# A change to a kernel

A Trainium2 kernel in raw Bass. Each change is traced through the code before it is run; then its result is given, and at the end why.

## The inputs

From the reference program:

~~~python
kernel_name = 'mk_perceiver_d1_seqx_r4_4e488f'
~~~

The reference program's inputs, by name, type and shape:

~~~text
x: float32 [64, 32, 256]
ctx_768: float32 [64, 257, 192]
mask_BxS_bf1: bool [64, 32]
mask_BxS2_bf1: bool [64, 257]
L0_xattn_Wq: float32 [256, 128]
L0_xattn_Wk: float32 [192, 128]
L0_xattn_Wv: float32 [192, 256]
L0_xattn_W_film_in: float32 [256, 512]
L0_xattn_b_film_in: float32 [512]
L0_xattn_W_film_out: float32 [256, 512]
L0_xattn_b_film_out: float32 [512]
L0_xattn_g_norm_in: float32 [256]
L0_xattn_b_norm_in: float32 [256]
L0_xattn_g_norm_out: float32 [256]
L0_xattn_b_norm_out: float32 [256]
L0_xattn_g_ffn: float32 [256]
L0_xattn_b_ffn: float32 [256]
L0_xattn_W1: float32 [256, 1024]
L0_xattn_b1: float32 [1024]
L0_xattn_W2: float32 [1024, 256]
L0_xattn_b2: float32 [256]
L0_xattn_log_dt: float32 [256]
L0_xattn_A_re: float32 [256, 64]
L0_xattn_A_im: float32 [256, 64]
L0_xattn_C_re: float32 [256, 64]
L0_xattn_C_im: float32 [256, 64]
L0_xattn_D_skip: float32 [256]
L0_xattn_mod_gate: float32 []
L0_attn_wq: float32 [256, 256]
L0_attn_wk: float32 [256, 256]
L0_attn_wv: float32 [256, 256]
L0_attn_wo: float32 [256, 256]
L0_ffn_w1: float32 [8, 256, 128]
L0_ffn_b1: float32 [8, 128]
L0_ffn_w2: float32 [8, 128, 256]
L0_ffn_b2: float32 [8, 256]
L0_ffn_centroids: float32 [8, 256]
L0_ffn_w_route: float32 [8, 256]
~~~

## The kernel

This version passes the check below. Parts that the changes do not touch are left out, as marked.

~~~python
from contextlib import ExitStack
import numpy as np
import concourse.bass as bass
from concourse import mybir
from concourse.alu_op_type import AluOpType as ALU
F32 = mybir.dt.float32
I32 = mybir.dt.int32
U8 = mybir.dt.uint8
ACT = mybir.ActivationFunctionType
AXX = mybir.AxisListType.X
ET = mybir.EngineType
NB, T, D = 64, 32, 256
G, DV = 257, 192
H, DH = 4, 32
TOPK, NS = 32, 64
HID, NE = 1024, 8
BT = 128 // T
NT = NB // BT
# ... lines 19 to 30 left out
class Tile:
    def __init__(self, base, c):
        self.base, self.c, self.p = base, c, c % 2
        self.static = isinstance(base, int)
        self.n = base + c
    def count(self, per, more):
        if self.static:
            v = per * (self.base + self.c) + more
            return v if v > 0 else None
        return self.base * per + (per * self.c + more)
    def half(self, per, more):
        if self.static:
            v = per * ((self.base + self.c) // 2) + more
            return v if v > 0 else None
        return self.base * (per // 2) + (per * (self.c // 2) + more)
def wait(eng, sem, value):
    if value is not None:
        eng.wait_ge(sem, value)
# ... lines 49 to 52 left out
def build(nc, d, out):
    with ExitStack() as ctx:
# ... lines 55 to 63 left out
        ident = sb("ident", [128, 128])
        sel = sb("sel", [128, T])
        block_mask = sb("block_mask", [128, BT, T])
        wq = sb("wq", [128, 2, 128])
        wk_pad = sb("wk_pad", [128, H, DV])
        film1 = sb("film1", [128, 4 * D])
        film2 = sb("film2", [65, 4 * D])
        w1 = sb("w1", [128, 2, HID])
        expw = sb("expw", [128, NPOW, D])
        w2 = expw[:, 0:HID // 128, :]
        b1 = sb("b1", [128, HID // 128])
# ... lines 75 to 77 left out
        qk_w = sb("qk_w", [128, 2, D])
        wv_w = sb("wv_w", [128, 2, D])
        wo_w = sb("wo_w", [128, 2, D])
        route = sb("route", [128, 2, 2 * NE])
        e_w1 = sb("e_w1", [128, 2, HID])
        e_w2 = expw[:, HID // 128:HID // 128 + NE, :]
        e_b1 = sb("e_b1", [128, NE])
# ... lines 85 to 92 left out
        ctx_l = [sb(f"ctx_l{i}", [128, DV]) for i in range(2)]
# ... lines 94 to 108 left out
        xln = [sb(f"xln{i}", [128, D]) for i in range(2)]
        xhat = [sb(f"xhat{i}", [128, D]) for i in range(2)]
        xT = sb("xT", [128, D])
        qT = sb("qT", [128, 128])
        qk1 = sb("qk1", [128, BT, H, T])
# ... lines 114 to 116 left out
        am = sb("am", [128, G])
        qk2 = sb("qk2", [65, BT, H, T])
# ... lines 119 to 154 left out
        xT3 = over("ang", D)
        act2 = over("ang", NE, 128)
# ... lines 157 to 188 left out
        var_x = sb("var_x", [128, 2, NT])
# ... lines 190 to 196 left out
        bffn = sb("bffn", [128, 2])
        b1raw = sb("b1raw", [128, HID // 128])
        awq = e_w1[:, 0, 0:2 * D].rearrange("p (a b) -> p a b", a=2)
        awk = e_w1[:, 0, 2 * D:4 * D].rearrange("p (a b) -> p a b", a=2)
        wvT = e_w1[:, 1, 0:2 * DV].rearrange("p (a b) -> p a b", a=2)
        cent = sb("cent", [NE, D])
        cent2 = ang[0:NE, 0, :]
        cent_s = sb("cent_s", [NE, 1])
        cent_r = sb("cent_r", [NE, 1])
        vm8 = sb("vm8", [NB, G], U8)
        valid = flat["ang"][0:NB, D:D + G]
        vm = sb("vm", [NB, G])
# ... lines 209 to 211 left out
        S = [pb("S0"), pb("S1")]
        PA = pb("PA")
        B0, B1 = pb("B0"), pb("B1")
        C0 = pb("C0")
        D0, D1 = pb("D0"), pb("D1")
        names = ("ld_w ld_film ld_s4 ld_cent ld_any scratch_out wk_zero chain_v chain_a chain_g chain_p "
                 "bnx_done rsx_done ldx setup_dt setup_ang setup_mul setup_exp setup_turn setup_red setup_sin setup_prod kt_mm kt_sb kf_mm kf_sb "
                 "film_mm film_sb b1_mm w1_sb b1_sb ld_w2 qkw_mm qkw_sb cent_ss cent_rs cent_n cent_t setup_v ones_set tm_ready "
                 "xln_v xT_mm xT_a qT_mm qT_a qk_mm qk_a sc_mm mr1_v nmax_v exp_a prob_v rsum_v wsel_g am_mm am_a amT_mm amT_a z_mm z_v zT_mm zT_a "
                 "fin_mm xf_v fwd_mm had_v inv_mm y_a y_mm xt_v st0_v rs0_g xtb_g hn_v hT_mm hT_a w1a_mm w1b_mm ga_a gb_a h2_mm xt2_v st1_v rs1_g "
                 "xb_g x1_v st2_v rs2_g xl2_v xT2_mm xT2_a v_mm v_a s_mm nmaxc_v pc_a pt_v r_mm r_a o2_mm x2_v st3_v rs3_g inorm_g "
                 "xl3_v xT3_mm xT3_a lg_mm dots_a nbest_v ed_a gate_v gT_mm gT_a e1a_mm e1b_mm g2a_a g2b_a eo_mm acc_v fin_v bn_v av_v").split()
# ... lines 224 to 227 left out
        st_out = [sem("st_out0"), sem("st_out1")]
        LD_CENT, LD_S4, LD_FILM, LD_W, LD_W2 = 16 * 13, 16 * 14, 16 * 8, 16 * 17, 16 * 3
# ... lines 230 to 235 stand in the diff
            with nc.Fori(0, LOOPS - 1, 2, engines=(engine,)) as base:
                for n in range(2):
                    step(*tiles(base, LOOP0 + n))
            for n in range(LOOP0 + LOOPS, NT + 3):
                step(*tiles(0, n))
        block = ctx.enter_context(nc.Block())
        @block.sync
        def _(sp):
# ... lines 244 to 248 left out
            load(ident[:, :], d["ident"], "ld_cent")
            load(cent[:, :], d["cent"], "ld_cent")
            load(sel[:, :], d["sel"], "ld_cent")
            load(wq[:, :, :], d["Wq"], "ld_cent")
            for h in range(H):
                load(tm8[T * h:T * h + T, :], d["tmaskT"], "ld_cent")
            sp.wait_ge(s["wk_zero"], 1)
            for h in range(H):
                load(wk_pad[DH * h:DH * h + DH, h, :], d["WkT"][DH * h:DH * h + DH, :], "ld_cent")
# ... lines 258 to 267 left out
            load(mask_dram.rearrange("a (b g) -> (a b) g", b=BT), vm[:, :], "scratch_out")
# ... lines 269 to 271 left out
            late_loads = [
# ... lines 273 to 277 left out
                (w1[:, :, :], d["W1"], "ld_w"), (b1raw[:, :], d["b1"], "ld_w"), (gffn[:, :], d["g_ffn"], "ld_w"), (bffn[:, :], d["b_ffn"], "ld_w"),
# ... lines 279 to 283 left out
            def step(a, b, c, dd):
                if a:
                    wait(sp, s["z_v"], a.count(1, -1))
                    at = ld_ctx[a.p]
                    sp.dma_start(ctx_t1[a.p][:, :, :], d["ctxT1"][a.n]).then_inc(at, 16)
                    sp.dma_start(ctx_t2[a.p][0:64, :, :], d["ctxT2"][a.n]).then_inc(at, 16)
                    sp.dma_start(ctx_t2[a.p][64:65, :, :], mask_dram[a.n].rearrange("(o b g) -> o b g", o=1, b=BT)).then_inc(at, 16)
                    sp.dma_start(ctx_n[a.p][:, :, :, :], d["ctx_n"][a.n]).then_inc(at, 16)
                    for k in range(BT):
                        sp.dma_start(ctx_l[a.p][T * k:T * k + T, :], d["ctx_l"][a.n, k].broadcast_to([T, DV])).then_inc(at, 16)
                if dd:
                    wait(sp, s["fin_v"], dd.count(1, 1))
                    sp.dma_start(out[dd.n], out_sb[dd.p][:, :]).then_inc(st_out[dd.p], 16)
# ... lines 297 to 312 left out
            for p in range(2):
                sp.wait_ge(st_out[p], 16 * NT // 2)
        N_CTX = 16 * (4 + BT)
        @block.gpsimd
        def _(pool):
# ... lines 318 to 341 left out
            nc.gpsimd.memset(wk_pad[:, :, :], 0.0).then_inc(s["wk_zero"], 1)
            pool.wait_ge(s["wk_zero"], 1)
            nc.gpsimd.memset(qk2[64:65, :, :, :], 1.0).then_inc(s["ones_set"], 1)
# ... lines 345 to 380 left out
            def step(a, b, c, dd):
                def weights(t, q):
                    wait_apart(pool, chains["tm"], t.count(1, 1), passed_g)
                    wait_apart(pool, s["rsum_v"], t.count(2, q + 1), passed_g)
                    wait_apart(pool, s["am_mm"], t.count(1, 0), passed_g)
                    for k in (2 * q, 2 * q + 1):
                        nc.gpsimd.tensor_scalar(wsel[:, k, :], sel[:, :], rsum_row[:, k:k + 1], tm_tile[:, k:k + 1], ALU.mult, ALU.mult).then_inc(s["wsel_g"], 1)
                if b:
                    weights(b, 1)
                if a:
                    wait_apart(pool, s["wsel_g"], a.count(4, 0), passed_g)
                    nc.gpsimd.tensor_copy(tm_tile[:, :], text_m[:, bass.ds(a.n * BT, BT)]).then_inc(chains["tm"], 1)
                if c:
                    wait_apart(pool, s["x1_v"], c.count(1, 0), passed_g)
                    nc.gpsimd.tensor_tensor(xb_c[:, :], x_all[:, c.n, :], bout[:, :], ALU.add).then_inc(s["xb_g"], 1)
                    norm(1, c)
                    norm(2, c)
                if b:
                    norm(0, b)
                    nc.gpsimd.tensor_tensor(xt_b[:, :], xt[:, :], b2[:, :], ALU.add).then_inc(s["xtb_g"], 1)
                if c:
                    norm(3, c)
                    length(c)
                if a:
                    weights(a, 0)
            step(*tiles(0, 0))
            pool.wait_ge(s["kf_sb"], 1)
            pool.wait_ge(s["ld_w"], LD_W)
            run(ET.Pool, step)
        @block.scalar
        def _(act):
            A = nc.scalar.activation
            def copy(dst, src, done):
                A(dst, src, ACT.Copy).then_inc(s[done], 1)
            def gelus(dst, half, bank, bias, mm, done, tile):
                wait(act, s[mm], tile.count(1, 1))
# ... lines 417 to 446 stand in the diff
                    wait(act, s["nbest_v"], one(dd))
                    A(e_d[:, :], logit[:, :], ACT.Exp, bias=nbest[:, :]).then_inc(s["ed_a"], 1)
                if b:
# ... lines 450 to 465 stand in the diff
                    wait(act, s["v_mm"], one(c))
                    A(xmT[:, :], C0[:, D:2 * D], ACT.Copy)
                    copy(v_c[:, :], C0[:, 0:D], "v_a")
                if b:
                    wait(act, s["inv_mm"], one(b))
                    copy(yb[:, :], B0[:, D:2 * D], "y_a")
                if c:
                    wait(act, s["nmaxc_v"], one(c))
                    A(p_c[:, :], C0[:, D:D + T], ACT.Exp, bias=nmax_c[:, :], accum_out=sum_c[:, :]).then_inc(s["pc_a"], 1)
                if dd:
                    gelus(act2, 1, D0, e_b1, "e1b_mm", "g2b_a", dd)
# ... lines 477 to 485 stand in the diff
            A(logdt[:, :], logdt[:, :], ACT.Exp).then_inc(s["setup_dt"], 1)
            act.wait_ge(s["setup_ang"], 1)
            for j, power in enumerate(WEXP):
                A(ang[:, j, :], s4a[:, 1, :], ACT.Copy, scale=float(power)).then_inc(s["setup_mul"], 1)
            act.wait_ge(s["setup_mul"], NPOW)
            A(ang[:, NPOW:NPOW + NP, :], ang[:, 0:NP, :], ACT.Identity, scale=1 / TWO_PI, bias=phase[:, 0:1])
            A(ang[:, NPOW + NP:2 * NPOW, :], ang[:, NP:NPOW, :], ACT.Identity, scale=1 / TWO_PI, bias=phase[:, 1:2]).then_inc(s["setup_turn"], 1)
# ... lines 493 to 498 stand in the diff
            A(ang[:, NP:NPOW, :], ang[:, NP:NPOW, :], ACT.Sin, bias=phase[:, 3:4]).then_inc(s["setup_sin"], 1)
            act.wait_ge(s["kt_mm"], 1)
            copy(kern_t[:, :], D1[0:T, 0:D], "kt_sb")
            act.wait_ge(s["kf_mm"], 1)
            for k in range(2):
                A(kern_f[:, k, :], D1[:, k * D:(k + 1) * D], ACT.Copy)
            copy(kern_f[:, 2, :], D0[:, 0:D], "kf_sb")
            run(ET.Activation, step)
        @block.vector
        def _(dve):
# ... lines 509 to 515 left out
            for t in range(NT):
# ... lines 517 to 522 left out
            V.tensor_scalar(vm[:, :], valid, MASKED, -MASKED, ALU.mult, ALU.add)
# ... lines 524 to 526 left out
            link(V.tensor_tensor(cent2[:, :], cent[:, :], cent[:, :], ALU.mult))
# ... lines 528 to 533 left out
            V.scalar_tensor_tensor(text_m[:, :], text_m[:, :], 1.0 / H, anyb[:, :], ALU.mult, ALU.mult).then_inc(s["tm_ready"], 1)
            dve.wait_ge(s["rsx_done"], 1)
            def setup_late():
                dve.wait_ge(s["setup_turn"], 1)
                turn = ang[:, NPOW:2 * NPOW, :]
                link(V.tensor_scalar(turn, turn, MAGIC, -MAGIC, ALU.add, ALU.add))
                link(V.scalar_tensor_tensor(ang[:, 0:NPOW, :], turn, -PI_HI, ang[:, 0:NPOW, :], ALU.mult, ALU.add))
# ... lines 541 to 554 left out
                V.scalar_tensor_tensor(film2[r, D:2 * D], brow[r, D:2 * D], mgate[r, :], brow2[r, D:2 * D], ALU.mult, ALU.add)
                V.tensor_scalar(film2[r, 2 * D:3 * D], brow[r, 2 * D:3 * D], mgate[r, :], 1.0, ALU.mult, ALU.add)
# ... lines 557 to 562 left out
                V.tensor_scalar(s4c[lo, 0, :], expw[lo, 1, :], -1.0, None, ALU.add)
                V.tensor_scalar(s4c[hi, 0, :], expw[hi, NPOW - 1, :], -1.0, None, ALU.add)
# ... lines 565 to 576 left out
                tt(t2, t2, t3, ALU.add)
                link(tt(t4, t4, t5, ALU.add))
# ... lines 579 to 583 left out
                tt(t1, t1, t3, ALU.add)
# ... lines 585 to 588 left out
                wide = lambda v, n: v.rearrange("p (o b) -> p o b", o=1).broadcast_to([128, n, D])
                tt(uu[:, 0, :], expw[:, 0, :], t1, ALU.mult)
                tt(uu[:, 1:4, :], expw[:, 8:11, :], wide(t1, 3), ALU.mult)
                link(tt(expw[:, 11:15, :], expw[:, 11:15, :], wide(t3, 4), ALU.mult))
                link(tt(uu[:, :, :], uu[:, :, :], expw[:, 11:15, :], ALU.add))
                for k in range(4):
                    ins = tt(ang[:, 8 * k:8 * k + 8, :], expw[:, 0:8, :], uu[:, k, :].rearrange("p (o b) -> p o b", o=1).broadcast_to([128, 8, D]), ALU.mult)
                ins.then_inc(s["setup_prod"], 1)
                dve.wait_ge(s["b1_mm"], 1)
                V.tensor_tensor(b1[:, :], S[0][:, 0:HID // 128], b1raw[:, :], ALU.add)
                for k in range(2):
                    V.tensor_scalar(w1[:, k, :], w1[:, k, :], gffn[:, k:k + 1], None, ALU.mult)
                dve.wait_ge(s["qkw_mm"], 1)
                V.tensor_scalar(qk_w[:, :, :].rearrange("p a b -> p (a b)"), C0[:, :], 0.25, None, ALU.mult).then_inc(s["b1_sb"], 1)
                dve.wait_ge(s["cent_rs"], 1)
                link(V.tensor_scalar(cent_r[:, :], cent_r[:, :], 1e12, None, ALU.min))
                V.tensor_scalar(cent[:, :], cent[:, :], cent_r[:, :], None, ALU.mult).then_inc(s["cent_n"], 1)
                dve.wait_ge(s["cent_t"], 1)
                V.tensor_copy(route[:, :, NE:2 * NE], S[1][:, 0:2 * NE].rearrange("p (a b) -> p a b", a=2)).then_inc(s["qkw_sb"], 1)
                dve.wait_ge(s["kf_sb"], 1)
            def stats(k, src, tile, done):
                V.bn_stats(bn[k][:, :], src).then_inc(chains[f"bn{k}"], 1)
                wait_apart(dve, chains[f"bn{k}"], tile.count(1, 1), passed_v)
                V.bn_aggr(mv[k][:, :], bn[k][:, :]).then_inc(s[done], 1)
            def norm_input(t):
# ... lines 614 to 621 stand in the diff
                        V.max(top[:, 2 * q + k, 0:8], S[k][:, 0:G]).then_inc(chains["top"], 1)
                    wait(dve, chains["top"], a.count(16, TOP_AT[q][0] + 2))
                    V.tensor_scalar(nmax[:, 2 * q:2 * q + 2], top[:, 2 * q:2 * q + 2, 0], -SCALE, None, ALU.mult).then_inc(s["nmax_v"], 1)
                def take(a, q):
# ... lines 626 to 637 stand in the diff
                def probs(a, q):
                    wait(dve, s["am_mm"], a.count(1, 0))
                    for k in range(2):
                        wait(dve, chains["taken"], a.count(12, 6 * q + 4 + k + 1))
                        wait(dve, s["exp_a"], a.count(4, 2 * q + k + 1))
# ... lines 643 to 647 left out
                def gated(ks):
                    for k in ks:
                        bank = (D1, D0)[k // 2 % 2][:, k % 2 * D:k % 2 * D + D]
                        wait(dve, s["eo_mm"], dd.count(NE + 1, min(k // 2 * 2 + 2, NE + 1)))
                        if k == 0:
                            wait(dve, s["gate_v"], one(dd))
                            V.scalar_tensor_tensor(acc[0][:, :], bank, gate[:, 0:1], x2[dd.p][:, :], ALU.mult, ALU.add).then_inc(s["acc_v"], 1)
                        elif k == 1:
                            V.tensor_scalar(acc[1][:, :], bank, gate[:, 1:2], None, ALU.mult).then_inc(s["acc_v"], 1)
                        else:
                            wait(dve, s["acc_v"], dd.count(NE + 1, k - 1))
                            if k < NE:
                                V.scalar_tensor_tensor(acc[k % 2][:, :], bank, gate[:, k:k + 1], acc[k % 2][:, :], ALU.mult, ALU.add).then_inc(s["acc_v"], 1)
                            else:
                                V.tensor_tensor(acc[0][:, :], bank, acc[0][:, :], ALU.add).then_inc(s["acc_v"], 1)
# ... lines 663 to 665 left out
                if b:
                    top8(b, 1, 3)
                if b:
                    probs(b, 1)
                if c:
                    wait(dve, s["h2_mm"], one(c))
                    wait(dve, s["xtb_g"], one(c))
# ... lines 673 to 678 stand in the diff
                    V.scalar_tensor_tensor(logit[:, :], dots[:, NE:2 * NE], inorm[:, :], dots[:, 0:NE], ALU.mult, ALU.add).then_inc(chains["logit"], 1)
                    wait_apart(dve, chains["logit"], one(dd), passed_v)
# ... lines 681 to 687 left out
                if c:
                    wait(dve, chains["u"], c.count(2, 1))
                    V.tensor_tensor(u_c[:, :], u_c[:, :], gout[:, :], ALU.mult).then_inc(chains["u"], 1)
# ... lines 691 to 704 stand in the diff
                if dd:
                    wait(dve, chains["pg"], one(dd))
# ... lines 707 to 710 left out
                if b:
                    wait(dve, s["fin_mm"], one(b))
                    wait(dve, chains["xhat"], one(b))
                    V.tensor_tensor(xf[:, :], xhat[b.p][:, :], B0[:, 0:D], ALU.mult).then_inc(chains["xf"], 1)
                    wait(dve, chains["xf"], one(b))
                    V.tensor_tensor(xf[:, :], xf[:, :], B0[:, D:2 * D], ALU.add).then_inc(s["xf_v"], 1)
# ... lines 717 to 719 left out
                if a:
                    top8(a, 0, 1)
                if b:
                    wait(dve, s["fwd_mm"], one(b))
                    V.tensor_tensor(had[:, 0:2, :].rearrange("p a b -> p (a b)"), B1[:, :], kern_f[:, 0:2, :].rearrange("p a b -> p (a b)"), ALU.mult)
                    V.tensor_tensor(had[:, 2, :], B0[:, 0:D], kern_f[:, 2, :], ALU.mult).then_inc(s["had_v"], 1)
                if a:
# ... lines 727 to 736 stand in the diff
                    wait(dve, chains["rsc"], one(c))
                    V.tensor_scalar(pn_c[:, :], p_c[:, :], rsum_c[:, :], None, ALU.mult).then_inc(chains["pn"], 1)
# ... lines 739 to 741 left out
                    V.tensor_tensor(pT_blk[:, :, :], pT_c[:, :].rearrange("p (o t) -> p o t", o=1).broadcast_to([128, BT, T]), block_mask[:, :, :], ALU.mult).then_inc(s["pt_v"], 1)
                if b:
                    wait(dve, s["y_a"], one(b))
                    wait(dve, s["y_mm"], one(b))
                    V.tensor_tensor(yb[:, :], yb[:, :], B1[:, 0:D], ALU.mult).then_inc(chains["yb"], 1)
                    wait(dve, chains["yb"], b.count(2, 1))
                    V.tensor_tensor(yb[:, :], yb[:, :], B1[:, D:2 * D], ALU.add).then_inc(chains["yb"], 1)
                if b:
                    wait(dve, chains["yb"], b.count(2, 2))
                    V.tensor_tensor(xt[:, :], yb[:, :], xln[b.p][:, :], ALU.add).then_inc(s["xt_v"], 1)
                    wait_apart(dve, s["xt_v"], one(b), passed_v)
# ... lines 753 to 761 stand in the diff
                    wait(dve, s["rs0_g"], one(b))
                    V.tensor_scalar(hn[:, :], xt[:, :], mv[0][:, 0:1], rstd[0][:, 0:1], ALU.subtract, ALU.mult).then_inc(s["hn_v"], 1)
                if c:
                    wait_apart(dve, s["x2_v"], one(c), passed_v)
# ... lines 766 to 773 stand in the diff
                    gated(range(6, 8))
                if a:
                    top8(a, 1, 2)
                if dd:
                    gated(range(8, NE + 1))
                if dd:
# ... lines 780 to 794 stand in the diff
            def transposes(dst, src, done):
# ... lines 796 to 803 stand in the diff
                        pe_ctx = a.half(N_CTX, N_CTX)
                        wait(pe, ld_ctx[a.p], pe_ctx)
                    if k >= 2:
                        wait(pe, s["mr1_v"], a.count(4, k - 1))
                        wait(pe, s["exp_a"], a.count(4, k - 1))
                    bank = S[k % 2]
                    MM(bank[:, 0:G], qk1[:, k, :, :].rearrange("p h t -> p (h t)"), ctx_t1[a.p][:, k, :], start=True, stop=False)
                    MM(bank[:, 0:G], qk2[:, k, :, :].rearrange("p h t -> p (h t)"), ctx_t2[a.p][:, k, :], start=False, stop=True).then_inc(s["sc_mm"], 1)
                def wide(half, bank, w, xs, done, ms=range(4)):
                    for m in ms:
                        at = 128 * (4 * half + m)
                        for k in range(2):
                            ins = MM(bank[:, 128 * m:128 * m + 128], w[:, k, at:at + 128], xs[:, 128 * k:128 * k + 128], start=k == 0, stop=k == 1)
                    if done:
                        ins.then_inc(s[done], 1)
                def experts(ks):
                    for k in ks:
                        bank = (D1, D0)[k // 2 % 2][:, k % 2 * D:k % 2 * D + D]
                        if k == 0:
                            wait(pe, s["g2a_a"], one(dd))
                        elif k == 2:
                            wait(pe, s["g2b_a"], one(dd))
                        elif k >= 4 and k % 2 == 0:
                            wait(pe, s["acc_v"], dd.count(NE + 1, k - 2))
                        if k == NE:
                            wait(pe, s["gT_a"], one(dd))
                            MM(bank, gateT[:, :], e_b2[:, :], start=True, stop=True).then_inc(s["eo_mm"], 1)
                        else:
                            MM(bank, act2[:, k, :], e_w2[:, k, :], start=True, stop=True).then_inc(s["eo_mm"], 1)
                def down(half):
                    wait(pe, s[("ga_a", "gb_a")[half]], one(c))
                    for k in range(4 * half, 4 * half + 4):
# ... lines 836 to 867 stand in the diff
                        ins = MM(D0[:, D:D + 2 * NE], xT3[:, 128 * k:128 * k + 128], route[:, k, :], start=k == 0, stop=k == 1)
                    ins.then_inc(s["lg_mm"], 1)
                    wide(0, D1, e_w1, xT3, "e1a_mm")
                if b:
                    wait(pe, s["prob_v"], b.count(4, 4))
                    wait(pe, s["wsel_g"], b.count(4, 4))
# ... lines 874 to 888 stand in the diff
                        for m in range(2):
# ... lines 890 to 903 stand in the diff
                    MM(B0[:, :], zT1[:, :], film1[:, 0:512], start=True, stop=False)
                    MM(B0[:, :], zT2[:, :], film2[:, 0:512], start=False, stop=True).then_inc(s["fin_mm"], 1)
                if dd:
                    wait(pe, s["gate_v"], one(dd))
                    TR(PA[0:NE, 0:128], gate[:, :], ident[:, :]).then_inc(s["gT_mm"], 1)
                if a:
                    scores(2)
                if b:
                    wait(pe, s["xf_v"], one(b))
                    wait(pe, s["xt2_v"], b.count(1, 0))
                    for k, bank in enumerate((B1[:, 0:D], B1[:, D:2 * D], B0[:, 0:D])):
                        ins = MM(bank, dft_x[:, k, :], xf[:, :], start=True, stop=True)
                    ins.then_inc(s["fwd_mm"], 1)
                if c:
                    wait(pe, s["xl2_v"], one(c))
                    wait(pe, s["x2_v"], c.count(1, 0))
                    transposes(C0, xl2, "xT2_mm")
                if a:
                    scores(3)
                if c:
                    wait(pe, s["xT2_a"], one(c))
                    for m in range(2):
                        for k in range(2):
                            ins = MM(C0[:, D + 128 * m:D + 128 * m + 128], qk_w[:, k, 128 * m:128 * m + 128], xT2[:, 128 * k:128 * k + 128], start=k == 0, stop=k == 1)
                    for k in range(2):
                        ins = MM(C0[:, 0:D], xT2[:, 128 * k:128 * k + 128], wv_w[:, k, :], start=k == 0, stop=k == 1)
                    ins.then_inc(s["v_mm"], 1)
                if b:
                    wait(pe, s["had_v"], one(b))
                    for k in range(3):
                        ins = MM(B0[:, D:2 * D], dft_y[:, k, :], had[:, k, :], start=k == 0, stop=k == 2)
                    ins.then_inc(s["inv_mm"], 1)
                if c:
                    wait(pe, s["v_a"], one(c))
                    for k in range(BT):
                        rows = slice(T * k, T * k + T)
                        for m in range(2):
                            cols = slice(128 * m + T * k, 128 * m + T * k + T)
                            ins = MM(C0[rows, D:D + T], xmT[:, cols], xT2[:, cols], start=m == 0, stop=m == 1)
                    ins.then_inc(s["s_mm"], 1)
                if b:
                    MM(B1[:, :], zT1[:, :], film1[:, 512:1024], start=True, stop=False)
                    MM(B1[:, :], zT2[:, :], film2[:, 512:1024], start=False, stop=True).then_inc(s["y_mm"], 1)
                if dd:
                    experts(range(0, 2))
                if c:
                    wait(pe, s["pt_v"], one(c))
                    for k in range(BT):
                        for j in range(4):
                            vals = v_c[:, :].rearrange("p (j2 j t) -> p j2 j t", j2=2, j=4)[:, :, j, :]
                            o = C0[T * j:T * j + T, D + 64 * k:D + 64 * k + 64].rearrange("p (a t) -> p a t", a=2)
                            ins = MM(o, pT_blk[:, k, :], vals, start=True, stop=True)
                    ins.then_inc(s["r_mm"], 1)
                if dd:
                    experts(range(2, 4))
                if c:
                    wait(pe, s["r_a"], one(c))
                    for k in range(2):
                        ins = MM(C0[:, 0:D], r_c[:, k, :, :].rearrange("p b t -> p (b t)"), wo_w[:, k, :], start=k == 0, stop=k == 1)
# ... lines 963 to 981 stand in the diff
                for f, bank in enumerate((f_in, f_out)):
                    for k in range(2):
                        ins = MM(bank[0:m, :], wvT[:, k, rows], wff[:, k, f * 512:f * 512 + 512], start=k == 0, stop=k == 1)
            ins.then_inc(s["film_mm"], 1)
            pe.wait_ge(s["ld_w"], LD_W)
            pe.wait_ge(s["mr1_v"], 4)
            pe.wait_ge(s["exp_a"], 4)
            for m in range(HID // 128):
                for k in range(2):
                    ins = MM(S[0][:, m:m + 1], w1[:, k, 128 * m:128 * m + 128], bffn[:, k:k + 1], start=k == 0, stop=k == 1)
            ins.then_inc(s["b1_mm"], 1)
            for m in range(2):
                for k in range(2):
                    ins = MM(C0[:, m * D:m * D + D], awq[:, k, 128 * m:128 * m + 128], awk[:, k, :], start=k == 0, stop=k == 1)
            ins.then_inc(s["qkw_mm"], 1)
            pe.wait_ge(s["cent_n"], 1)
            pe.wait_ge(s["b1_sb"], 1)
            for k in range(2):
                ins = TR(S[1][:, NE * k:NE * k + NE], cent[:, 128 * k:128 * k + 128], ident[0:NE, 0:NE])
            ins.then_inc(s["cent_t"], 1)
            pe.wait_ge(s["film_sb"], 1)
            pe.wait_ge(s["setup_prod"], 1)
            for lag in range(T):
                MM(D1[0:T, 0:D], hot[:, T - 1 - lag:2 * T - 1 - lag], ang[:, lag, :], start=lag == 0, stop=False)
            MM(D1[0:T, 0:D], one0[:, :], dskip[:, :], start=False, stop=True).then_inc(s["kt_mm"], 1)
            pe.wait_ge(s["kt_sb"], 1)
            for k, bank in enumerate((D1[:, 0:D], D1[:, D:2 * D], D0[:, 0:D])):
                ins = MM(bank, dft_k[:, k, :], kern_t[:, :], start=True, stop=True)
            ins.then_inc(s["kf_mm"], 1)
            pe.wait_ge(s["kf_sb"], 1)
            pe.wait_ge(s["qkw_sb"], 1)
            pe.wait_ge(s["ld_w2"], LD_W2)
            run(ET.PE, step)
def _constants():
# ... lines 1016 to 1018 left out
    C, S = np.cos(ph), -np.sin(ph)
    one, alt, nil = np.ones((1, T)), ((-1.0) ** np.arange(T))[None], np.zeros((1, T))
    fx = [np.vstack([C + S, one]), np.vstack([C, alt]), np.vstack([S, nil])]
    fk = [np.vstack([C, one]), np.vstack([S - C, alt]), np.vstack([C + S, nil])]
    fy = [np.vstack([(C + S) * 2 / n, one / n]), np.vstack([S * 2 / n, alt / n]), np.vstack([-C * 2 / n, nil])]
    eye = np.eye(BT)
# ... lines 1025 to 1030 left out
    return {
        "ident": np.eye(128, dtype=f),
        "sel": np.tile(np.eye(T, dtype=f), (H, 1)),
        "block_mask": mask.reshape(128, BT, T).astype(f),
        "dft_x": np.stack([np.kron(eye, m.T) for m in fx], 1).astype(f),
        "dft_y": np.stack([np.kron(eye, m) for m in fy], 1).astype(f),
        "dft_k": np.stack([np.tile(m.T, (1, BT)) for m in fk], 1).astype(f),
# ... lines 1038 to 1085 left out
~~~

## The check

Each version is built for the chip and then run in the instruction-level simulator with its race detector on. The run must end, and the outputs must be finite and agree with the reference within bounds. A version can fail by a data race, a semaphore race, a deadlock, NaN or inf, wrong values, a read of memory that it has not written, or a refusal by the build. The simulator fills memory that was never written with NaN and refuses most reads of bytes that still belong to an earlier tile. The race detector takes semaphore waits and drains, with what follows from them, as order. Queue order serves between TensorE's matmuls and transposes, except in the row-tile case below; on another engine it does not order a compute instruction's write after an earlier compute instruction's read, whatever the distance. It also counts as data races, when nothing orders them, two engines on one PSUM bank and 32-partition quadrant, reads included; two matmuls from different row tiles of one tiling mode into one bank and quadrant; and two Pool instructions in which different Q7 cores both read or both write the same 16 partitions, the cores being counted from each operand's start partition. A wait on an engine's compute instruction covers its earlier compute instructions. Most reads of SBUF or PSUM bytes last written under another tensor's name are refused, padding included.

## Change 1, to the kernel above

~~~diff
--- before.py
+++ after.py
@@ -230,6 +230,8 @@
         LOOP0, LOOPS = 3, (NT - 3) // 2 * 2
         def tiles(base, first):
             return [Tile(base, first - k) if not isinstance(base, int) or 0 <= first - k < NT else None for k in range(4)]
+        def next_tile(a):
+            return None if not a or (a.static and a.n == NT - 1) else Tile(a.base, a.c + 1)
         def run(engine, step):
             for n in range(1, LOOP0):
                 step(*tiles(0, n))
@@ -417,30 +419,34 @@
                 for k in range(4 * half, 4 * half + 4):
                     ins = A(dst[:, k, :], bank[:, 128 * (k % 4):128 * (k % 4) + 128], ACT.Gelu, bias=bias[:, k:k + 1])
                 ins.then_inc(s[done], 1)
+            def query(a):
+                wait(act, s["xT_mm"], a.count(1, 1))
+                copy(xT[:, :], PA[:, 0:D], "xT_a")
+                wait(act, s["qT_mm"], a.count(1, 1))
+                copy(qT[:, :], PA[:, D:D + 128], "qT_a")
+            def keyed(a):
+                wait(act, s["qk_mm"], a.count(1, 1))
+                A(qk1[:, :, :, :].rearrange("p b h t -> p h b t"), S[0][:, :].rearrange("p (h b t) -> p h b t", h=H, b=BT), ACT.Copy)
+                A(qk2[0:64, :, :, :].rearrange("p b h t -> p h b t"), S[1][0:64, :].rearrange("p (h b t) -> p h b t", h=H, b=BT), ACT.Copy).then_inc(s["qk_a"], 1)
             def step(a, b, c, dd):
                 one = lambda t: t.count(1, 1)
+                following = next_tile(a)
                 def exps(q):
                     for k in range(2):
                         wait(act, s["mr1_v"], a.count(4, 2 * q + k + 1))
                         A(expo[:, 2 * q + k, :], S[k][:, 0:G], ACT.Exp, bias=nmax[:, 2 * q + k:2 * q + k + 1], scale=SCALE).then_inc(s["exp_a"], 1)
-                if a:
-                    wait(act, s["xT_mm"], one(a))
-                    copy(xT[:, :], PA[:, 0:D], "xT_a")
-                    wait(act, s["qT_mm"], one(a))
-                    copy(qT[:, :], PA[:, D:D + 128], "qT_a")
                 if dd:
                     wait(act, s["xT3_mm"], one(dd))
                     copy(xT3[:, :], D0[:, 0:D], "xT3_a")
-                if a:
-                    wait(act, s["qk_mm"], one(a))
-                    A(qk1[:, :, :, :].rearrange("p b h t -> p h b t"), S[0][:, :].rearrange("p (h b t) -> p h b t", h=H, b=BT), ACT.Copy)
-                    A(qk2[0:64, :, :, :].rearrange("p b h t -> p h b t"), S[1][0:64, :].rearrange("p (h b t) -> p h b t", h=H, b=BT), ACT.Copy).then_inc(s["qk_a"], 1)
                 if dd:
                     wait(act, s["lg_mm"], one(dd))
                     copy(dots[:, :], D0[:, D:D + 2 * NE], "dots_a")
                 if b:
                     wait(act, s["am_mm"], one(b))
                     copy(am[:, :], PA[:, 0:G], "am_a")
+                if a:
+                    exps(0)
+                if b:
                     wait(act, s["amT_mm"], one(b))
                     copy(amT[:, :, :].rearrange("p a b -> p (a b)"), PA[:, 0:256], "amT_a")
                 if dd:
@@ -450,16 +456,13 @@
                     wait(act, s["zT_mm"], one(b))
                     A(zT1[:, :], PA[:, 256:384], ACT.Copy)
                     A(zT2[0:64, :], PA[0:64, 384:512], ACT.Copy).then_inc(s["zT_a"], 1)
-                if a:
-                    exps(0)
                 if dd:
                     wait(act, s["gT_mm"], one(dd))
                     copy(gateT[:, :], PA[0:NE, 0:128], "gT_a")
+                    gelus(act2, 0, D1, e_b1, "e1a_mm", "g2a_a", dd)
                 if c:
                     wait(act, s["xT2_mm"], one(c))
                     copy(xT2[:, :], C0[:, 0:D], "xT2_a")
-                if dd:
-                    gelus(act2, 0, D1, e_b1, "e1a_mm", "g2a_a", dd)
                 if a:
                     exps(1)
                 if c:
@@ -477,9 +480,14 @@
                 if c:
                     wait(act, s["r_mm"], one(c))
                     A(r_c[:, :, :, :].rearrange("p j b t -> p b j t"), C0[:, D:2 * D].rearrange("p (b j t) -> p b j t", b=BT, j=2), ACT.Copy).then_inc(s["r_a"], 1)
+                if following:
+                    query(following)
                 if b:
                     wait(act, s["hT_mm"], one(b))
                     copy(hT[:, :], B0[:, 0:D], "hT_a")
+                if following:
+                    keyed(following)
+                if b:
                     gelus(act1, 0, B1, b1, "w1a_mm", "ga_a", b)
                     gelus(act1, 1, B0, b1, "w1b_mm", "gb_a", b)
             act.wait_ge(s["ld_s4"], LD_S4)
@@ -493,6 +501,8 @@
             for j, power in enumerate(WEXP):
                 ins = A(expw[:, j, :], s4a[:, 0, :], ACT.Exp, scale=float(power))
             ins.then_inc(s["setup_exp"], 1)
+            query(Tile(0, 0))
+            keyed(Tile(0, 0))
             step(*tiles(0, 0))
             act.wait_ge(s["setup_red"], 1)
             A(ang[:, 0:NP, :], ang[:, 0:NP, :], ACT.Sin, bias=phase[:, 2:3])
@@ -614,8 +624,9 @@
                 V.tensor_scalar(xln[t.p][:, :], x_all[:, t.n, :], mean_x[:, t.n, 0:1], rs_x[:, 0, bass.ds(t.n, 1)], ALU.subtract, ALU.mult).then_inc(s["xln_v"], 1)
                 V.tensor_scalar(xhat[t.p][:, :], x_all[:, t.n, :], mean_x[:, t.n, 0:1], rs_x[:, 1, bass.ds(t.n, 1)], ALU.subtract, ALU.mult).then_inc(chains["xhat"], 1)
             TOP_AT = ((0, 2, 6, 8), (4, 10, 12, 14))
-            def step(a, b, c, dd, following):
+            def step(a, b, c, dd):
                 one = lambda t: t.count(1, 1)
+                following = next_tile(a)
                 def maxima(a, q):
                     for k in range(2):
                         wait_apart(dve, s["sc_mm"], a.count(4, 2 * q + k + 1), passed_v)
@@ -626,12 +637,16 @@
                     for k in range(2):
                         V.match_replace(work[:, 2 * q + k, :], top[:, 2 * q + k, 0:8], S[k][:, 0:G], TAKEN).then_inc(s["mr1_v"], 1)
                 def top8(a, q, r8):
+                    find8(a, q, r8)
+                    take8(a, q, r8)
+                def find8(a, q, r8):
                     for k in range(2):
                         if r8 == 1:
                             wait_apart(dve, s["mr1_v"], a.count(4, 2 * q + k + 1), passed_v)
                         else:
                             wait_apart(dve, chains["taken"], a.count(12, 6 * q + 2 * (r8 - 2) + k + 1), passed_v)
                         V.max(top[:, 2 * q + k, 8 * r8:8 * r8 + 8], work[:, 2 * q + k, :]).then_inc(chains["top"], 1)
+                def take8(a, q, r8):
                     for k in range(2):
                         wait_apart(dve, chains["top"], a.count(16, TOP_AT[q][r8] + k + 1), passed_v)
                         V.match_replace(work[:, 2 * q + k, :], top[:, 2 * q + k, 8 * r8:8 * r8 + 8], work[:, 2 * q + k, :], TAKEN).then_inc(chains["taken"], 1)
@@ -673,6 +688,9 @@
                     V.tensor_tensor(xt2[:, :], xt_b[:, :], B1[:, 0:D], ALU.add).then_inc(s["xt2_v"], 1)
                     wait_apart(dve, s["xt2_v"], one(c), passed_v)
                     stats(1, xt2[:, :], c, "st1_v")
+                if a:
+                    maxima(a, 0)
+                    take(a, 0)
                 if dd:
                     wait(dve, s["dots_a"], one(dd))
                     wait(dve, s["inorm_g"], one(dd))
@@ -691,14 +709,12 @@
                     wait(dve, chains["u"], c.count(2, 2))
                     wait(dve, s["xb_g"], one(c))
                     V.tensor_tensor(x1[:, :], u_c[:, :], xb_c[:, :], ALU.add).then_inc(s["x1_v"], 1)
+                if b:
+                    wait(dve, s["z_mm"], one(b))
+                    V.scalar_tensor_tensor(z[:, :], ctx_l[b.p][:, :], am[:, G - 1:G], PA[:, 0:DV], ALU.mult, ALU.add).then_inc(s["z_v"], 1)
+                if c:
                     wait_apart(dve, s["x1_v"], one(c), passed_v)
                     stats(2, x1[:, :], c, "st2_v")
-                if b:
-                    wait(dve, s["z_mm"], one(b))
-                    V.scalar_tensor_tensor(z[:, :], ctx_l[b.p][:, :], am[:, G - 1:G], PA[:, 0:DV], ALU.mult, ALU.add).then_inc(s["z_v"], 1)
-                if a:
-                    maxima(a, 0)
-                    take(a, 0)
                 if dd:
                     wait(dve, s["ed_a"], one(dd))
                     V.scalar_tensor_tensor(pg[:, :], logit[:, :], best[:, 1:2], e_d[:, :], ALU.is_ge, ALU.mult, accum_out=sum_d[:, :]).then_inc(chains["pg"], 1)
@@ -727,10 +743,11 @@
                     maxima(a, 1)
                     take(a, 1)
                     top8(a, 0, 2)
-                    top8(a, 0, 3)
                 if c:
                     wait(dve, s["s_mm"], one(c))
                     V.reduce_max(nmax_c[:, :], C0[:, D:D + T], AXX, negate=True).then_inc(s["nmaxc_v"], 1)
+                if a:
+                    find8(a, 0, 3)
                 if c:
                     wait(dve, s["pc_a"], one(c))
                     V.reciprocal(rsum_c[:, :], sum_c[:, :]).then_inc(chains["rsc"], 1)
@@ -753,9 +770,13 @@
                     stats(0, xt[:, :], b, "st0_v")
                 if dd:
                     gated(range(0, 4))
+                if following:
+                    norm_input(following)
                 if c:
                     wait(dve, s["o2_mm"], one(c))
                     V.tensor_tensor(x2[c.p][:, :], x1[:, :], C0[:, 0:D], ALU.add).then_inc(s["x2_v"], 1)
+                if a:
+                    take8(a, 0, 3)
                 if dd:
                     gated(range(4, 6))
                 if b:
@@ -766,8 +787,6 @@
                     stats(3, x2[c.p][:, :], c, "st3_v")
                 if a:
                     probs(a, 0)
-                if following:
-                    norm_input(following)
                 if a:
                     top8(a, 1, 1)
                 if dd:
@@ -780,15 +799,10 @@
                     wait(dve, s["acc_v"], dd.count(NE + 1, NE + 1))
                     wait(dve, st_out[dd.p], dd.half(16, 0))
                     V.tensor_tensor(out_sb[dd.p][:, :], acc[0][:, :], acc[1][:, :], ALU.add).then_inc(s["fin_v"], 1)
-            def step_on(a, b, c, dd):
-                following = None
-                if a and not (a.static and a.n == NT - 1):
-                    following = Tile(a.base, a.c + 1)
-                step(a, b, c, dd, following)
             norm_input(Tile(0, 0))
-            step_on(*tiles(0, 0))
+            step(*tiles(0, 0))
             setup_late()
-            run(ET.DVE, step_on)
+            run(ET.DVE, step)
         @block.tensor
         def _(pe):
             MM, TR = nc.tensor.matmul, nc.tensor.transpose
@@ -796,8 +810,25 @@
                 for k in range(2):
                     ins = TR(dst[:, 128 * k:128 * k + 128], src[:, 128 * k:128 * k + 128], ident[:, :])
                 ins.then_inc(s[done], 1)
+            def transposed(a):
+                wait(pe, s["xln_v"], a.count(1, 1))
+                transposes(PA, xln[a.p], "xT_mm")
+            def query(a):
+                wait(pe, s["xT_a"], a.count(1, 1))
+                for k in range(2):
+                    ins = MM(PA[:, D:D + 128], wq[:, k, :], xT[:, 128 * k:128 * k + 128], start=k == 0, stop=k == 1)
+                ins.then_inc(s["qT_mm"], 1)
+            def keyed(a):
+                wait(pe, s["qT_a"], a.count(1, 1))
+                wait(pe, s["mr1_v"], a.count(4, 0))
+                wait(pe, s["exp_a"], a.count(4, 0))
+                for h in range(H):
+                    MM(S[0][:, 128 * h:128 * h + 128], wk_pad[:, h, 0:128], qT[:, :], start=True, stop=True)
+                    ins = MM(S[1][0:64, 128 * h:128 * h + 128], wk_pad[:, h, 128:DV], qT[:, :], start=True, stop=True)
+                ins.then_inc(s["qk_mm"], 1)
             def step(a, b, c, dd):
                 one = lambda t: t.count(1, 1)
+                following = next_tile(a)
                 def scores(k):
                     wait(pe, s["qk_a"], one(a))
                     if k == 0:
@@ -836,32 +867,16 @@
                         ins = MM(B1[:, 0:D], act1[:, k, :], w2[:, k, :], start=k == 0, stop=k == HID // 128 - 1)
                     if half == 1:
                         ins.then_inc(s["h2_mm"], 1)
-                if a:
-                    wait(pe, s["xln_v"], one(a))
-                    if dd:
-                        wait(pe, s["gT_a"], dd.count(1, 0))
-                    transposes(PA, xln[a.p], "xT_mm")
                 if c:
                     down(0)
-                if a:
-                    wait(pe, s["xT_a"], one(a))
-                    for k in range(2):
-                        ins = MM(PA[:, D:D + 128], wq[:, k, :], xT[:, 128 * k:128 * k + 128], start=k == 0, stop=k == 1)
-                    ins.then_inc(s["qT_mm"], 1)
-                if c:
                     down(1)
                 if dd:
                     wait(pe, s["xl3_v"], one(dd))
                     wait(pe, s["acc_v"], dd.count(NE + 1, 0))
                     transposes(D0, xl3, "xT3_mm")
                 if a:
-                    wait(pe, s["qT_a"], one(a))
-                    wait(pe, s["mr1_v"], a.count(4, 0))
-                    wait(pe, s["exp_a"], a.count(4, 0))
-                    for h in range(H):
-                        MM(S[0][:, 128 * h:128 * h + 128], wk_pad[:, h, 0:128], qT[:, :], start=True, stop=True)
-                        ins = MM(S[1][0:64, 128 * h:128 * h + 128], wk_pad[:, h, 128:DV], qT[:, :], start=True, stop=True)
-                    ins.then_inc(s["qk_mm"], 1)
+                    scores(0)
+                    scores(1)
                 if dd:
                     wait(pe, s["xT3_a"], one(dd))
                     for k in range(2):
@@ -874,15 +889,13 @@
                     for k in range(BT):
                         ins = MM(PA[T * k:T * k + T, 0:G], wsel[:, k, :], prob[:, k, :], start=True, stop=True)
                     ins.then_inc(s["am_mm"], 1)
-                if a:
-                    scores(0)
-                if b:
                     wait(pe, s["am_a"], one(b))
                     for k in range(2):
                         ins = TR(PA[:, 128 * k:128 * k + 128], am[:, 128 * k:128 * k + 128], ident[:, :])
                     ins.then_inc(s["amT_mm"], 1)
-                if a:
-                    scores(1)
+                if dd:
+                    wait(pe, s["dots_a"], one(dd))
+                    wide(1, D0, e_w1, xT3, None, range(2))
                 if b:
                     wait(pe, s["amT_a"], one(b))
                     for k in range(BT):
@@ -890,14 +903,11 @@
                             ins = MM(PA[T * k:T * k + T, 0:DV], amT[:, m, T * k:T * k + T], ctx_n[b.p][:, k, m, :], start=m == 0, stop=m == 1)
                     ins.then_inc(s["z_mm"], 1)
                 if dd:
-                    wait(pe, s["dots_a"], one(dd))
-                    wide(1, D0, e_w1, xT3, None, range(2))
+                    wide(1, D0, e_w1, xT3, "e1b_mm", range(2, 4))
                 if b:
                     wait(pe, s["z_v"], one(b))
                     TR(PA[:, 256:384], z[:, 0:128], ident[:, :])
                     TR(PA[0:64, 384:512], z[:, 128:DV], ident[:, :]).then_inc(s["zT_mm"], 1)
-                if dd:
-                    wide(1, D0, e_w1, xT3, "e1b_mm", range(2, 4))
                 if b:
                     wait(pe, s["zT_a"], one(b))
                     wait(pe, s["gb_a"], b.count(1, 0))
@@ -963,19 +973,31 @@
                     ins.then_inc(s["o2_mm"], 1)
                 if dd:
                     experts(range(4, 6))
+                if following:
+                    if dd:
+                        wait(pe, s["gT_a"], one(dd))
+                    transposed(following)
+                if dd:
                     experts(range(6, 8))
+                if following:
+                    query(following)
                 if b:
                     wait(pe, s["hn_v"], one(b))
                     wait(pe, s["xt_v"], one(b))
                     transposes(B0, hn, "hT_mm")
-                if dd:
-                    experts(range(8, NE + 1))
+                if following:
+                    keyed(following)
                 if b:
                     wait(pe, s["hT_a"], one(b))
                     wide(0, B1, w1, hT, "w1a_mm")
+                if dd:
+                    experts(range(8, NE + 1))
                     wide(1, B0, w1, hT, "w1b_mm")
             pe.wait_ge(s["ld_cent"], LD_CENT)
             pe.wait_ge(s["ones_set"], 2)
+            transposed(Tile(0, 0))
+            query(Tile(0, 0))
+            keyed(Tile(0, 0))
             step(*tiles(0, 0))
             pe.wait_ge(s["ld_film"], LD_FILM)
             for rows, m, (f_in, f_out) in ((slice(0, 128), 128, (B0, B1)), (slice(128, 192), 64, (D0, D1))):
~~~

### Trace

1. Hunks in order.
- Helper: `next_tile(a)` gives tile a+1, or None after the last tile.
- Activation: the x/q copies (`xT_a`, `qT_a`, from PA) and the key copies (`qk_a`, from S0/S1) leave the head of `step`. They become `query`/`keyed`, called for tile 0 before step 0 and for `following` near the end of each step. `exps(0)` moves up to just after `am_a`, and the first expert gelu moves before `xT2_a`.
- Vector: `following` is computed in `step`, `top8` splits into `find8`/`take8`, `maxima(a, 0)` and `take(a, 0)` move up, `z_v` moves before `stats(2)`, and `norm_input(following)` moves before `x2_v`. `step_on` is gone.
- PE: `transposed`/`query`/`keyed` (PA, S0, S1) run for tile 0 up front and for `following` at the step tail. `scores(0)` and `scores(1)` move up, the expert `wide` pieces move, and `experts(range(8, NE + 1))` moves beside the last two `wide` calls.

2. Trip n=0, with a=tile 0 and the rest None. PE runs `transposed(0)` (xln_v 1), `query(0)` (xT_a 1) and `keyed(0)` (qT_a 1; `mr1_v` and `exp_a` counts are 0, so None). Activation has `query(Tile(0,0))` and `keyed(Tile(0,0))` before its step 0, giving qk_a=1. PE's `scores(0)` and `scores(1)` wait for `qk_a` 1, so overwriting S0/S1 is ordered after those copies. `exps(0)` needs mr1_v 1 and 2 from `take(a, 0)`, whose scores PE has issued. Scores 2 and 3 need mr1_v 1, 2 and exp_a 1, 2. The prologue advances.

3. Does step 0's tail circle? `following` = tile 1. Vector's `norm_input(1)` comes after find8/take8 of tile 0 and brings xln_v to 2. PE transposes into PA, Activation copies (xT_a=2), PE writes PA[:, 256:384] (qT_mm=2), Activation copies (qT_a=2). PE `keyed(1)` waits `mr1_v` >= 4 and `exp_a` >= 4, both reached by round q=1, then writes S0 all 512 columns and S1[0:64], giving qk_mm=2. Activation's `keyed(1)` then reads S0 and S1 and raises qk_a to 2. No cycle.

4. What does PE do next on those banks? After step 0 it enters setup. Previously no tile-1 key data existed at this point, because the key matmuls of tile 1 were in step 1, after `pe.wait_ge(s["kf_sb"], 1)`. The printed setup is `wait ld_film`, film matmuls into B0/B1/D0/D1, `wait ld_w`, `pe.wait_ge(s["mr1_v"], 4)`, `pe.wait_ge(s["exp_a"], 4)`, then `MM(S[0][:, m:m + 1], w1..., bffn...)` for m=0..7.

5. Is this write to S0 columns 0..7 ordered after Activation's `A(qk1..., S[0][:, :]..., ACT.Copy)` for tile 1? The exp_a value 4 is produced by `exps(1)`, which precedes `query(following)` and `keyed(following)` in Activation's queue. A wait on exp_a 4 covers only what comes before it. mr1_v 4 is Vector's and is earlier still. The completion of the read is signalled by `qk_a` reaching 2, and PE first waits for that in `scores` of step 1. So PE can write S0 while Activation still reads it. PE order between its own matmuls gives nothing about Activation.

6. Could a load semaphore carry that order? Some late-load lines are left out. In the passing code, qk_a 2 came only in step 1, after PE had finished setup. A load required by setup could not have waited for it without hanging. A later Activation event such as `setup_sin` could order it only if SP held `ld_film` or `ld_w` on it. Nothing printed shows that.

7. Is S1's setup write equally exposed? `TR(S[1]...)` waits `b1_sb`, which Vector raises after `setup_prod`. The middle of that Vector setup is left out, so whether it waits for `setup_sin`, which follows Activation's step 0, is not visible. The S0 case does not need it.

8. The consequences at S0 are a PSUM bank-and-quadrant conflict between TensorE write and ScalarE read, which the Trainium skill's PSUM page says the hardware does not arbitrate, and also overlapping bytes 0..31 of the bank. Under a late Activation, qk1 for head 0 would receive bias sums.

9. PE tail, new nesting: `if b: wait hT_a; wide(0, ..., "w1a_mm")`, then `if dd: experts(range(8, NE + 1)); wide(1, B0, w1, hT, "w1b_mm")`. The second `wide` now sits under `if dd`. At n=1, b=tile 0 and dd=None, so `w1b_mm` stays 0. Activation at n=1 runs `gelus(act1, 1, B0, b1, "w1b_mm", "gb_a", b)` and waits for 1. PE at n=2 has c=tile 0, and `down(1)` waits `gb_a` >= 1. The first possible increment of w1b_mm is at n=3, behind that wait. This is a certain hang in step 2.

10. Remaining places. PA reuse by `transposed(following)`: gT_a with dd, else PE has already waited for zT_a and z_v of b, so closed. `take8(a, 0, 3)` precedes `probs(a, 0)`, which waits on `taken`; order kept. `gated(8..)` on Vector follows `hn_v`, so moving experts(8) after hT_a makes no new cycle.

11. Weighing: two faults. The hang is certain but lies at step 2. The unordered S0 write lies in setup between steps 0 and 1, and a detector that reasons by semaphores sees it on every schedule. The race is therefore expected first, with deadlock as the alternative if races were reported only for a completed run or a hidden load wait supplied the order.

Verdict before the run: it fails with a data race (chance of passing: 2 in 100).

### Result

The version failed with a data race.

~~~text
PsumBankConflict: PSUM bank conflict (core 0): Activation READ(S0) and the earlier PE WRITE(S0) both use PSUM bank 0, partitions 0-31, and nothing orders them: the earlier instruction is PE instruction #41 and engine Activation is only synchronized with PE instructions through #32.
Prior Instruction I-3378 :  PE Matmult wait:S[exp_a]>=4 out=[dt.float32@S0_set:[[512, 128], [1, 1]]] in=[dt.float32@bffn_set:[[2, 128], [1, 1]], dt.float32@w1_set:[[2048, 128], [1, 128]]] start_tensor_calc=True stop_tensor_calc=False tile_size=(128, 128) tile_position=(0, 0) 
Current Instruction I-1295 : ACT Activation wait:S[qk_mm]>=2 out=[dt.float32@qk1_set:[[512, 128], [32, 4], [128, 4], [1, 32]]] in=[dt.float32@S0_set:[[512, 128], [1, 512]], 0, 1, 0] func=ActivationFunctionType.Copy 
~~~

## Trying a fix

Step 5 found this race: PE #41 is the `bffn` matmul waiting `exp_a` >= 4, and I-1295 is Activation's `qk_mm` >= 2 read of S0. Setup must wait `qk_a` 2. Step 9's misplaced `w1b_mm` call under `if dd` also needs its own `if b`.

~~~diff
--- before.py
+++ after.py
@@ -993,4 +993,5 @@
                 if dd:
                     experts(range(8, NE + 1))
+                if b:
                     wide(1, B0, w1, hT, "w1b_mm")
             pe.wait_ge(s["ld_cent"], LD_CENT)
@@ -1009,4 +1010,5 @@
             pe.wait_ge(s["mr1_v"], 4)
             pe.wait_ge(s["exp_a"], 4)
+            pe.wait_ge(s["qk_a"], 2)
             for m in range(HID // 128):
                 for k in range(2):
~~~

`qk_a` 2 is raised after Activation's S0 and S1 reads in step 0, before it waits for `setup_red`, so the wait orders both setup writes and closes no cycle. With `if b`, `w1b_mm` rises once per tile from step 1 and not again after the last tile. The remaining risk is a reordered piece whose protection rests on left-out waits, chiefly Vector's moved top-8 and norm lines; the printed counts agree there. Chance of passing: 83 in 100.

The patched version passed the check.

The pass confirms that the two edits together suffice; the patched version was not run on a chip. The `qk_a` wait cures the race at the cost of holding PE's b1 sums, and what follows them, until tile 1's key copies are done. The hoisted work stays. PE's queue carries the wait to the `TR(S[1]...)` writes, so no second wait is needed. No run tested the `if b:` line alone.

## Why change 1 failed

The rule, from the message and the Trainium skill's PSUM page: two engines on one bank and quadrant need an order, because the hardware does not arbitrate and colliding reads mostly return wrong data. Before the change, tile 1's keys were written in step 1, after setup; the last earlier S0 readers were tile 0's `match_replace` and `exps`, covered by the old waits. A chip would be exposed whenever Activation lags (not run).

The trace in hindsight. Step 5 decided it, and the result settles step 6's doubt: no left-out load wait ordered the pair.

Step 3 is false in "comes after find8/take8 of tile 0": `norm_input(following)` stands before `take8(a, 0, 3)`. The verdict does not rest on it.

Step 10's PA reason does not hold at n=0, where `b` is None: there PE's `qT_a` wait in `keyed(Tile(0, 0))` closes the reuse.

Step 7 rested on left-out lines, and the message does not name S1. In the patched version the question falls away, since the new wait also stands before that write.

Step 9's hang recounts correctly. The patched version does not have it, since `if b:` again guards `wide(1, B0, w1, hT, "w1b_mm")`. No run shows that hang.

To carry over. When a tile's work is hoisted from the head of one step to the tail of the step before, check any one-off code that runs between those steps and reuses the same memory. Its accesses must be ordered against the hoisted accesses of other engines, in PSUM wherever they share a bank and quadrant, and not only against the previous tile's.
